# A change to a kernel

A Trainium2 kernel in raw Bass. Each change is traced through the code before it is run; then its result is given, and at the end why.

## The inputs

From the reference program:

~~~python
kernel_name = 'mk_xattn_ffn_d1_seqx_r2_4e2d91'
~~~

The reference program's inputs, by name, type and shape:

~~~text
x: float32 [8, 512, 2048]
ctx_4096: float32 [8, 512, 2048]
L0_xattn_Wt: float32 [512, 512]
L0_xattn_Wp: float32 [512, 512]
L0_xattn_Wg: float32 [512, 512]
L0_xattn_Wz: float32 [512, 64]
L0_xattn_gn_w: float32 [512]
L0_xattn_gn_b: float32 [512]
L0_ffn_up: float32 [16, 128, 512]
L0_ffn_down: float32 [16, 512, 128]
L0_ffn_perm: int32 [2048]
~~~

## The kernel

This version passes the check below. Parts that the changes do not touch are left out, as marked.

~~~python
from collections import Counter, defaultdict
from contextlib import ExitStack
import concourse.bass as bass
from concourse import mybir
F32 = mybir.dt.float32
F32R = mybir.dt.float32r
I32 = mybir.dt.int32
U32 = mybir.dt.uint32
ALU = mybir.AluOpType
ACT = mybir.ActivationFunctionType
AXIS = mybir.AxisListType
B = 8
C = 512
D = 2048
P = 128
NT = C // P
W = 512
NQ = D // W
ND = D // P
NM = 4
EPS = 1e-5
NRAW = 3
NFB = 6
TURN = [(15.9, 19.0, 22.3, 25.5)] + [(13.5, 17.7, 21.9, 26.1)] * 6
SBT = 5
CJ = 4
UPS = (0, 2, 3)
S_EARLY = ([(-1 + 0.2 * dt, 0.5 + 0.2 * dt) for dt in range(4)],
           [(2.0, 2.5), (2.25, 2.75), (3.0, 3.25), (3.5, 3.75)])
S_LOAD = (-13, -10, -7, -2.8, -1, 3.2, 4.8, 6.8)
YHEADS = {1: (8, 9), 2: (4, 5, 6, 7)}
S_FIRST = ((-5.9, -4.9, -3.9, -2.9), (-9.9, -7.9, -5.9, -3.9))
S_LATE = {4: 2.55, 5: 2.8, 6: 3.3, 7: 4.4}
def units(i):
    if i == 0:
        return []
    if i == 1:
        return [(h, [0]) for h in range(8, 16)]
    half = [8 * (i % 2) + h for h in range(8)]
    if i == 2:
        half = half[6:] + half[:6]
    ws = [(h, [i - 2, i - 1]) for h in half]
    if i == B - 1:
        rest = [8 * ((i + 1) % 2) + h for h in range(8)]
        ws = [(h, [i - 1]) for h in rest] + ws + [(h, [i]) for h in range(ND)]
    return ws
class Counts:
    def __init__(self):
        self.n = Counter()
        self.at = {}
    def up(self, signal, *key, sem=None, by=1):
        sem = sem or signal
        assert (signal, *key) not in self.at, (signal, key)
        self.n[sem] += by
        self.at[(signal, *key)] = (sem, self.n[sem])
        return (sem, self.n[sem])
    def dma(self, signal, *key, sem=None, count=1):
        return self.up(signal, *key, sem=sem, by=16 * count)
def plan():
    n = Counts()
    at, order, free, slot = n.at, [], {}, {}
# ... lines 62 to 64 left out
    def put(t, stage, *a):
        tasks.append((t, len(tasks), stage, a))
    def take(*buffers):
        return [t for k in buffers for t in held.pop(k, [])]
    def give(token, *buffers):
        for k in buffers:
            held[k].append(token)
    def ring(what, size):
        k = nxt[what] % size
        nxt[what] += 1
        return k
    def banks(k):
        return ("PP", k, 0), ("PP", k, 1)
    def parts(i):
        return (1, 2) if i == 0 or i % 2 else (2, 1)
    def s_half(i, dt):
        k = (dt + 2 * (i == 1)) % 4
        return ("R", 0 if k < 2 else parts(i)[0], k % 2)
    def y_unit(i, q):
        u, v = parts(i)
        return u if q % 2 else v
    def load_s(i, j):
        k = slot["s", i, j] = ring("raw", NRAW)
        free["s", i, j] = take(("raw", k))
        if (i, j) == (0, 0):
            n.dma("sfirst", count=2)
        n.dma("s", i, j, sem=f"raw{k}", count=2)
        order.append(("load_s", i, j))
    def s_hi(i, dt):
        free["shi", i, dt] = take(s_half(i, dt))
        slot["half", i, dt] = s_half(i, dt)[1:]
        give(n.up("shi", i, dt), ("raw", slot["s", i, dt // 2]))
        order.append(("s_hi", i, dt))
    def s_lo(i, dt):
        give(n.up("slo", i, dt), ("raw", slot["s", i, dt // 2]))
        order.append(("s_lo", i, dt))
    def s_mm(i, dt, c1):
        if dt == 0:
            free["sb", i, c1] = take(("PP", c1 // 2, c1 % 2))
        t = n.up("smm", i, dt, c1)
        if c1 == NT - 1:
            give(t, s_half(i, dt))
        order.append(("s_mm", i, dt, c1))
    def load_x(i, ct):
        free["x", i, ct] = take(("X", ct))
        n.dma("x", i, ct, sem=f"xin{ct}")
        order.append(("load_x", i, ct))
    def bn_x(i, ct, q):
        n.up("bn1", i, ct, q)
        order.append(("bn_x", i, ct, q))
    def aggr_x(i):
        for ct in range(NT):
            n.up("mv1", i, ct)
        free["nmu", i] = take(("nmu",))
        n.up("nmu", i)
        order.append(("aggr_x", i))
    def root_x(i):
        free["rs1", i] = take(("rs1",))
        n.up("ve1", i)
        n.up("rs1", i)
        order.append(("root_x", i))
    def load_c(i, q):
        k = slot["c", i, q] = ring("raw", NRAW)
        free["c", i, q] = take(("raw", k))
        n.dma("c", i, q, sem=f"raw{k}")
        order.append(("load_c", i, q))
    def y_hi(i, q):
        u = slot["y", i, q] = y_unit(i, q)
        free["yhi", i, q] = take(("R", u, 0), ("R", u, 1))
        give(n.up("yhi", i, q), ("raw", slot["c", i, q]))
        order.append(("y_hi", i, q))
    def y_lo(i, q):
        give(n.up("ylo", i, q), ("raw", slot["c", i, q]))
        order.append(("y_lo", i, q))
    def row_c(i, q, ct):
        if (q, ct) == (0, 0):
            free["cs", i] = take(("FB", CJ))
        t = n.up("cs", i, q, ct)
        give(t, ("raw", slot["c", i, q]))
        if (q, ct) == (NQ - 1, NT - 1):
            give(t, ("FB", CJ))
        order.append(("row_c", i, q, ct))
    def add_c(i, q, ct):
        give(n.up("xc", i, q, ct), ("raw", slot["c", i, q]))
        order.append(("add_c", i, q, ct))
    def sum_c(i):
        free["scol", i] = take(("scol",))
        n.up("sst", i, 0)
        n.up("sst", i, 1)
        order.append(("sum_c", i))
    def store_sum(i):
        give(n.dma("vs", i), ("scol",))
        order.append(("store_sum", i))
    def spread_sum(i):
        free["sb", i] = take(("FB", SBT))
        n.dma("sb", i, sem="sbt")
        order.append(("spread_sum", i))
    def s_fix(i, c1):
        t = n.up("sfix", i, c1)
        if c1 == NT - 1:
            give(t, ("FB", SBT), ("nmu",))
        order.append(("s_fix", i, c1))
    def s_evh(i, c1):
        if c1 == 0:
            free["sev", i] = take(("R", 0, 0), ("R", 0, 1))
        t = n.up("sevh", i, c1)
        give(t, ("PP", c1 // 2, c1 % 2))
        order.append(("s_evh", i, c1))
    def s_evl(i, c1):
        t = n.up("sevl", i, c1)
        give(t, ("PP", c1 // 2, c1 % 2))
        if c1 == NT - 1:
            give(t, ("rs1",))
        order.append(("s_evl", i, c1))
    def y_mm(i, q, ot):
        free["y", i, q, ot] = take(("PP", 2 + ot // 2, ot % 2))
        t = n.up("ymm", i, q, ot)
        if ot == NT - 1:
            give(t, ("R", slot["y", i, q], 0), ("R", slot["y", i, q], 1))
        order.append(("y_mm", i, q, ot))
    def y_ev(i, q, pr):
        free["z", i, q, pr] = take(("Z", q, 2 * pr), ("Z", q, 2 * pr + 1))
        give(n.up("yev", i, q, pr), *banks(2 + pr))
        order.append(("y_ev", i, q, pr))
    def bn_y(i, q, ot):
        n.up("bny", i, q, ot)
        order.append(("bn_y", i, q, ot))
    def aggr_y(i):
        free["mvy", i] = take(("mvy",))
        for ot in range(NT + 1):
            n.up("mvy", i, ot)
        order.append(("aggr_y", i))
    def load_wph(i):
        free["wphl", i] = take(("HX",))
        n.dma("wphl", i)
        order.append(("load_wph", i))
    def load_wpl(i):
        u = parts(i)[1]
        free["wpll", i] = take(("R", u, 0), ("R", u, 1))
        n.dma("wpll", i)
        order.append(("load_wpl", i))
    def load_wg(i):
        if i == 0:
            n.dma("wg", 0, sem="wg0")
        else:
            k = slot["wg", i] = slot["c", i, 3] if i < 3 else ring("raw", NRAW)
            free["wg", i] = take(("raw", k))
            n.dma("wg", i, sem=f"raw{k}")
        order.append(("load_wg", i))
    def v_mm(i, ot):
        free["v", i, ot] = take(("PP", ot // 2, ot % 2))
        t = n.up("vmm", i, ot)
        if ot == NT - 1:
            u = parts(i)[1]
            give(t, ("HX",), ("R", 0, 0), ("R", 0, 1))
            give(t, *([("R", u, 0), ("R", u, 1)] if i else [("G", 0), ("G", 1)]))
        order.append(("v_mm", i, ot))
    def v_att(i, ot):
        if ot == 0:
            free["att", i] = take(("att",))
        t = n.up("att", i, ot)
        give(t, ("PP", ot // 2, ot % 2))
        if ot == NT - 1:
            give(t, *([("raw", slot["wg", i])] if i else [("SM", 0), ("SM", 1)]))
        order.append(("v_att", i, ot))
    def g_bank(i):
        return (3, 1) if i == 0 else (1, 1)
    def g_mean_mm(i):
        free["gm", i] = take(("PP", *g_bank(i)))
        give(n.up("gmm", i, 0), ("att",))
        order.append(("g_mean_mm", i))
    def g_mean(i):
        for what in ("gm", "diff", "square", "sum", "att"):
            t = n.up("gst", i, what)
        order.append(("g_mean", i))
    def g_var_mm(i):
        n.up("gmm", i, 1)
        order.append(("g_var_mm", i))
    def g_var_a(i):
        give(n.up("gst", i, "va"), ("PP", *g_bank(i)))
        n.up("gst", i, "vaa")
        order.append(("g_var_a", i))
    def g_root(i):
        n.up("gpw", i, 0)
        n.up("gpw", i, 1)
        order.append(("g_root", i))
    def g_var_b(i):
        free["A", i] = take(("A",))
        free["bc", i] = take(("bc",))
        for what in ("r", "A", "mA", "bc"):
            n.up("gst", i, what)
        order.append(("g_var_b", i))
    def mean_x1(i):
        free["nm1", i] = take(("nm1",))
        t = [n.up("nm1", i, k) for k in range(2)]
        give(t[0], ("mvy",))
        give(t[1], ("scol",))
        order.append(("mean_x1", i))
    def x1_piece(i, ct, hf):
        t = n.up("x1", i, ct, hf)
        give(t, ("X", ct))
        if (ct, hf) == (NT - 1, 1):
            give(t, ("A",))
        order.append(("x1_piece", i, ct, hf))
    def square_x1(i, ct, hf):
        k = 2 * ct + hf
        if k == 0:
            free["sq", i] = take(("sq",))
        if i < B - 1:
            free["sqj", i, k] = take(*banks(2 + k % 2))
        t = n.up("sq", i, ct, hf)
        if i < B - 1:
            give(t, *banks(2 + k % 2))
        order.append(("square_x1", i, ct, hf))
    def sum_sq(i):
        free["vr", i] = take(("vr",))
        give(n.up("vr", i), ("sq",))
        order.append(("sum_sq", i))
    def root_x1(i):
        free["sd", i] = take(("sd",))
        for k in range(3):
            t = n.up("rs2", i, k)
            if k == 0:
                give(t, ("vr",))
        order.append(("root_x1", i))
    def shift_x1(i):
        free["nm2", i] = take(("nm2",))
        n.up("nm2", i)
        t = n.up("mb", i)
        give(t, ("bc",), ("nm1",))
        order.append(("shift_x1", i))
    def store_sd(i):
        give(n.dma("vq", i, count=8), ("sd",))
        order.append(("store_sd", i))
    def spread_sd(i):
        free["sm", i] = take(("SM", i % 2))
        n.dma("sdmb", i, sem=f"sdmb{i % 2}")
        order.append(("spread_sd", i))
    def xln2(i, ct):
        t = n.up("xln2", i, ct)
        if ct == NT - 1:
            give(t, ("nm2",))
        order.append(("xln2", i, ct))
    def turn(i, q, ct):
        if ct == 0:
            if i < B - 1:
                fb, sm = [("FB", k) for k in range(4)], [("SM", k) for k in range(2)]
                slot["tb", i, q] = sm if i == 0 and q % 2 else fb
            else:
                slot["tb", i, q] = [("raw", ring("raw", NRAW))]
            free["tb", i, q] = take(*slot["tb", i, q])
        t = n.up("tr", i, q, ct)
        give(t, ("Z", q, ct))
        order.append(("turn", i, q, ct))
    def store_x(i, q):
        give(n.dma("xg", i, q, sem=f"xg{q}", count=4), *slot["tb", i, q])
        order.append(("store_x", i, q))
    def raw_w(h):
        for i in YHEADS:
            if h in YHEADS[i]:
                return [("raw", slot["c", i, 1 + YHEADS[i].index(h) // 2])]
        k = 4 if h in (2, 3) else 2 * (h % 2)
        return [("FB", k), ("FB", k + 1)]
    def load_raw(h):
        sem = f"rh{h}" if h in YHEADS[1] + YHEADS[2] else f"rw{2 if h in (2, 3) else h % 2}"
        free["rw", h] = take(*raw_w(h))
        n.dma("rw", h, sem=sem, count=2)
        slot["rw", h] = raw_w(h)[0], sem
        order.append(("load_raw", h))
    def w_hi(h):
        k = h % 2
        free["wsp", h] = take(("WW", k, 0), ("WW", k, 1))
        give(n.up("whi", h), *raw_w(h))
        order.append(("w_hi", h))
    def w_lo(h):
        give(n.up("wlo", h), *raw_w(h))
        order.append(("w_lo", h))
    def keep_w(h):
        give(n.dma("wk", h, sem=f"wk{h % 2}"), ("WW", h % 2, 0), ("WW", h % 2, 1))
        order.append(("keep_w", h))
    def load_w(w, h, j):
        k = w % 2
        free["w", w, j] = take(("WW", k, j))
        n.dma("w", w, j, sem=f"w{k}{j}")
        order.append(("load_w", w, h, j))
    def gather(f, b, h):
        k = f % NFB
        free["g", f] = take(("FB", k))
        n.dma("g", f, sem=f"fb{k}")
        order.append(("gather", f, b, h))
    def g_hi(f, b):
        free["ghi", f] = take(("G", f % 2))
        n.up("ghi", f)
        order.append(("g_hi", f, b))
    def g_lo(f, b):
        n.up("glo", f)
        order.append(("g_lo", f, b))
    def resid(f, b):
        n.up("rmul", f)
        give(n.up("radd", f), ("SM", b % 2))
        order.append(("resid", f, b))
    def up_mm(f, p, k, w):
        slot["up", f, p] = k
        free["up", f, p] = take(*banks(k))
        t = n.up("up", f, p)
        give(t, ("WW", w % 2, 0))
        if p:
            give(t, ("G", f % 2))
        order.append(("up_mm", f, p, w))
    def gelu(f, p, kk, i):
        s = kk % 3
        buf = ("HX",) if s == 2 else ("R", parts(i)[0], s)
        slot["h", f, p] = buf
        free["h", f, p] = take(buf)
        n.up("hhi", f, p)
        n.up("gelu", f, p)
        order.append(("gelu", f, p))
    def h_lo(f, p):
        give(n.up("hlo", f, p), *banks(slot["up", f, p]))
        order.append(("h_lo", f, p))
    def dn_mm(f, p, w):
        if p == 0:
            free["dn", f] = take(("PP", 1, f % 2))
        t = n.up("dn", f, p)
        give(t, slot["h", f, p], ("WW", w % 2, 1))
        order.append(("dn_mm", f, p, w))
    def add_r(f):
        give(n.up("rr", f), ("PP", 1, f % 2))
        order.append(("add_r", f))
    def scatter(f, b, h):
        k = f % NFB
        give(n.dma("sc", f, sem=f"sc{k}"), ("FB", k))
        order.append(("scatter", f, b, h))
    def constants():
        n.up("half", 0)
        n.up("half", 1)
        for k in range(3):
            n.up("avg", k)
        n.up("bd0")
        order.append(("constants",))
    def load_setup():
        n.dma("wt")
        for g in range(2 * NT):
            n.dma("wz", g)
        for what in ("perm", "gw", "gb"):
            n.dma(what)
        order.append(("load_setup",))
    def load_wp():
        k = slot["wp"] = ring("raw", NRAW)
        free["wp"] = take(("raw", k))
        n.dma("wp", sem=f"raw{k}")
        order.append(("load_wp",))
    def wp_hi():
        give(n.up("wph"), ("raw", slot["wp"]))
        order.append(("wp_hi",))
    def wp_lo():
        give(n.up("wpl"), ("raw", slot["wp"]))
        order.append(("wp_lo",))
    def keep_wp():
        give(n.dma("wpk", count=2), ("HX",), ("G", 0), ("G", 1))
        order.append(("keep_wp",))
    def fold_mm():
        for pr in range(2):
            t = n.up("wc", pr)
        for q in range(NQ):
            for ct in range(NT):
                give(t, ("Z", q, ct))
        order.append(("fold_mm",))
    def fold_hi(pr):
        n.up("wch", pr)
        order.append(("fold_hi", pr))
    def fold_lo(pr):
        give(n.up("wcl", pr), *banks(2 + pr))
        order.append(("fold_lo", pr))
    put(-20, constants)
    put(3.2, load_setup)
    put(5.3, load_wp)
    put(8.0, wp_hi)
    put(8.1, wp_lo)
    put(9.5, keep_wp)
    put(9.5, fold_mm)
    for pr in range(2):
        put(10.5 + 0.1 * pr, fold_hi, pr)
        put(10.7 + 0.1 * pr, fold_lo, pr)
    for k, h in enumerate((10, 11, 12, 13, 14, 15, 0, 1, 2, 3)):
        t = 20 + 2.2 * k if k < 8 else 4.5 * k + 1
        put(t, load_raw, h)
        put(t + 4, w_hi, h)
        put(t + 4.1, w_lo, h)
        put(t + 4.2, keep_w, h)
    base = [0, 36, 88] + [88 + 68 * k for k in range(1, B - 2)]
    f = 0
    w = 0
    w_used = {}
    kept = []
    for i in range(B):
        s0 = base[i]
        y0, v0, f0 = s0 + 16, s0 + 32, s0 + 36
        first = i == 0
        late = 1.0 if i == 1 else 0
        for k, h in enumerate(YHEADS.get(i, ())):
            put(y0 + (3.6, 5.6)[k // 2] + late, load_raw, h)
            put(y0 + 8.0 + 1.8 * k + late, w_hi, h)
            put(y0 + 8.1 + 1.8 * k + late, w_lo, h)
            put(y0 + 8.2 + 1.8 * k + late, keep_w, h)
        for j in range(8):
            put(s0 + (S_LOAD[j] if i > 1 else (-14, -10, -8)[j] if i and j < 3 else 2 * j - (5 if i or j else 10)), load_s, i, j)
        for dt in range(ND):
            t = s0 + (dt - 2.6 if i < 2 else S_FIRST[i > 2][dt] if dt < 4 else S_LATE.get(dt, dt - 2.6))
            put(t, s_hi, i, dt)
            put(t + 0.2, s_lo, i, dt)
            for c1 in range(NT):
                put(s0 + (dt + 0.25 * c1 if i < 2 or dt > 3 else S_EARLY[c1 // 2][dt][c1 % 2]), s_mm, i, dt, c1)
        for q in range(NQ):
            for ct in range(NT):
                t = s0 + 6 + 2.1 * ct + 0.4 * q + (1.9 if ct == 3 else 0)
                t = 10.4 + 1.4 * ct + 0.22 * q if first else s0 + 10 + 1.9 * ct + 0.45 * q if i == 1 else t
                put(t, bn_x, i, ct, q)
        if first:
            for ct in range(NT):
                put(5.4 + 1.7 * ct, load_x, i, ct)
        put(y0 + 2.2, aggr_x, i)
        put(y0 + 2.3, root_x, i)
        for q, t in enumerate((s0 + 9, s0 + 11, s0 + 13, y0 + 1.5 + late)):
            put(t, load_c, i, q)
        put(y0 + (9 if 0 < i < 3 else 4.2), load_wg, i)
        for q, t in enumerate((y0 - 3, y0 + 0.4, y0 + 4.3, y0 + 8.3)):
            put(t, y_hi, i, q)
            put(t + 0.2, y_lo, i, q)
        for q, t in enumerate((y0 - 1, y0 + 1.2, y0 + 2.6, y0 + 4.6)):
            for ct in range(NT):
                put(t + 0.25 * ct + late, row_c, i, q, ct)
                put(y0 - 1.5 + 2.4 * q + 0.5 * ct + late, add_c, i, q, ct)
        put(y0 + 5.8 + late, sum_c, i)
        put(y0 + 5.9 + late, store_sum, i)
        put(y0 + 7.6 + late, spread_sum, i)
        for c1 in range(NT):
            put(y0 + 11.3 + (0.6 if i < 2 else 0) + 0.6 * c1, s_fix, i, c1)
            put(y0 + 11.5 + (0.6 if i < 2 else 0) + 0.6 * c1, s_evh, i, c1)
            put(y0 + 12.2 + (0.6 if i < 2 else 0) + 0.6 * c1, s_evl, i, c1)
        for q in range(NQ):
            for ot in range(NT):
                put(y0 + 4 * q + ot, y_mm, i, q, ot)
            for pr in range(2):
                t = y0 + 4 * q + 2 * pr + 2
                put(t, y_ev, i, q, pr)
                for e in range(2):
                    put(t + 0.6 + 0.5 * e, bn_y, i, q, 2 * pr + e)
        if i:
            put(y0 + 1, load_wph, i)
            put(y0 + 12.1, load_wpl, i)
        for ot in range(NT):
            put(v0 + ot + (0.5 if i and ot == NT - 1 else 0), v_mm, i, ot)
            put(v0 + ot + (1.4 if i and ot == NT - 1 else 0.95), v_att, i, ot)
        put(v0 + 3.4, aggr_y, i)
        put(f0 + 1.2, g_mean_mm, i)
        put(f0 + 1.25, g_mean, i)
        put(f0 + 2.3, g_var_mm, i)
        put(f0 + 2.35, g_var_a, i)
        put(f0 + 2.4, g_root, i)
        put(f0 + (3.9 if first else 5.25), g_var_b, i)
        last = i == B - 1
        for k in range(8):
            ct, hf = k // 2, k % 2
            t = f0 + 5 + 0.8 * k if first else f0 + 3.25 + 2 * (k + 2) if last else base[i + 1] - 0.3 + 0.95 * k
            put(t, x1_piece, i, ct, hf)
            put(t + (1.2 if last else 0.9), square_x1, i, ct, hf)
            if hf and not last:
                put(t + 0.1, load_x, i + 1, ct)
        put(f0 + (4.1 if first else 5.26), mean_x1, i)
        e = f0 + 12 if first else f0 + 22.8 if last else base[i + 1] + 8.6
        put(e, sum_sq, i)
        put(e + 0.1, root_x1, i)
        put(e + 0.9, shift_x1, i)
        put(e + 1.2, store_sd, i)
        put(f0 + 43 if last else f0 + 29.5 if i == 0 else e + 5, spread_sd, i)
        for ct in range(NT):
            put(e + 1.1 + (0.6 if first else 1.8 if last else 0.9) * ct, xln2, i, ct)
        for q in range(NQ):
            t = base[i + 1] + TURN[i][q] if not last else e + 5.8 + 2.6 * q
            for ct in range(NT):
                put(t + (0.6 if last else 0.25) * ct, turn, i, q, ct)
            put(t + (3 if last else 1.3), store_x, i, q)
        ws = units(i)
        gs = [(b, h, x) for x, (h, bs) in enumerate(ws) for b in bs]
        end = len(gs)
        for g, (b, h, x) in enumerate(gs):
            lead = f0 + 2 * g
            put(max(lead - 6.5, v0 - 4 + 0.1 * g if i < 3 else v0 - 3 if g == 0 else v0 - 1), gather, f, b, h)
            put(lead - (2.45 if g else 3.0), g_hi, f, b)
            put(lead - (2.1 if g else 2.8), g_lo, f, b)
            put(lead - 2.05, resid, f, b)
            for p in range(2):
                kk = 2 * g + p
                left = 2 * end - kk
                tu = f0 + (kk - 1 if kk else -1)
                td = f0 + kk + 1.5
                if left < 3:
                    td = f0 + 2 * end + (-0.5 * left if last else (1.5, 0)[left - 1])
                put(tu, up_mm, f, p, UPS[(kk - 2 * end) % 3], w + x)
                put(tu + 0.6, gelu, f, p, kk, i)
                put(tu + 1.2, h_lo, f, p)
                put(td, dn_mm, f, p, w + x)
                w_used[w + x] = (tu + 0.55, td + 0.55)
            put(td + 0.45, add_r, f)
            put(td + 0.6, scatter, f, b, h)
            f += 1
        for x, (h, bs) in enumerate(ws):
            for j in range(2):
                if x < 2 and i < 3:
                    kept.append((w + x, j, h))
                    continue
                t = w_used[w + x - 2][j] if w + x > 1 else 0
                t = max(t, y0 + 7 + 2 * x) if x < 2 else t
                put(t, load_w, w + x, h, j)
        w += len(ws)
    for t, _, stage, a in sorted(tasks, key=lambda t: t[:2]):
        stage(*a)
    for x, j, h in kept:
        at["w", x, j] = at["wlo", h]
    return order, at, free, slot, n.n
class Passed:
    def __init__(self, engine, sems):
        self.engine, self.sems, self.seen = engine, sems, {}
    def wait_ge(self, sem, value):
        if self.seen.get(sem, 0) < value:
            self.seen[sem] = value
            self.engine.wait_ge(self.sems[sem], value)
def build(nc, *args):
    with ExitStack() as ctx:
        build_in(nc, ctx, *args)
def build_in(nc, ctx, x, cx, xT, cT, Wt, WpT, Wg, WzT, gnw, gnb, up, down, perm, outs):
    def sb(name, shape, dt=F32):
        return ctx.enter_context(nc.sbuf_tensor(name, shape, dt))
    def f32(ap):
        return ap.bitcast(F32)
    order, at, free, slot, total = plan()
    S = {name: ctx.enter_context(nc.semaphore("s_" + name)) for name in total}
    PP = [ctx.enter_context(nc.psum_tensor(f"PP{k}", [P, 2, 512], F32)) for k in range(4)]
    X = sb("X", [P, NT, D])
    Z = sb("Z", [P, NT, D])
    R = [sb(f"R{k}", [P, 8, 512], F32R) for k in range(3)]
    HX = sb("HX", [P, 4, 512], F32R)
    RAW = [sb(f"RAW{k}", [P, 4, 512]) for k in range(NRAW)]
    WC = sb("WC", [P, 2, NT, C], F32R)
    WW = [sb(f"WW{k}", [P, 4, 512], F32R) for k in range(2)]
    GG = sb("GG", [P, 4, 512], F32R)
    G = [GG[:, 2 * k:2 * k + 2, :] for k in range(2)]
    FB = sb("FB", [P, NFB, 512])
    SMM = sb("SMM", [P, 4, 512])
    SM = [SMM[:, 2 * k:2 * k + 2, :] for k in range(2)]
# ... lines 616 to 618 left out
    gb = sb("gb", [P, NT])
    half = sb("half", [P, 2, NT])
    bn1 = sb("bn1", [P, NT, NQ * 6])
    bny = sb("bny", [P, NT, NQ * 6])
    mv1 = sb("mv1", [P, NT, 2])
    mvy = sb("mvy", [P, NT, 2])
# ... lines 625 to 629 left out
    nmu = sb("nmu", [P, NT])
    nm2 = sb("nm2", [P, NT])
    sxc = sb("sxc", [P, NT, NQ])
    scol = sb("scol", [P, 2, NT])
    sd = sb("sd", [P, 2, NT])
# ... lines 635 to 638 left out
    xg_d = [nc.dram_tensor(f"xg_scratch{b}", [D, C], F32, kind="Internal") for b in range(B)]
    w_d = nc.dram_tensor("w_scratch", [ND, P, 4, 512], F32, kind="Internal")
    wp_d = nc.dram_tensor("wp_scratch", [P, 8, 512], F32, kind="Internal")
    vs_d = nc.dram_tensor("vs_scratch", [B, C], F32, kind="Internal")
    vq_d = nc.dram_tensor("vq_scratch", [B, 2, C], F32, kind="Internal")
    def cols(k):
        return slice(k * W, (k + 1) * W)
    def part(k):
        return slice(k * P, (k + 1) * P)
    def raw_tile(h):
        name, k = slot["rw", h][0]
        return FB[:, k:k + 2, :] if name == "FB" else RAW[k][:, 2 * (h % 2):2 * (h % 2) + 2, :]
    def s_bank(c1):
        return PP[c1 // 2][:, c1 % 2, :]
    def s_tile(i, dt, lo):
        u, h = slot["half", i, dt]
        return R[u][:, 4 * h + 2 * lo:4 * h + 2 * lo + 2, :]
    def s_raw(i, dt):
        return RAW[slot["s", i, dt // 2]][:].rearrange("p (w t) c -> p w t c", w=2)[:, :, dt % 2, :]
    def h_tile(f, p, lo):
        name, *k = slot["h", f, p]
        if name == "HX":
            return HX[:, 2 * lo:2 * lo + 2, :]
        return R[k[0]][:, 4 * k[1] + 2 * lo:4 * k[1] + 2 * lo + 2, :]
    def wpl_unit(i):
        return R[2 if i % 2 else 1] if i else GG
    def wg_tile(i):
        return RAW[slot["wg", i]] if i else SMM
    def g_bank(i):
        return PP[3][:, 1, :] if i == 0 else PP[1][:, 1, :]
    def tb_tile(i, q):
        name, k = slot["tb", i, q][0]
        t = FB[:, 0:4, :] if name == "FB" else SMM[:] if name == "SM" else RAW[k][:]
        return t.rearrange("p a n -> p (a n)").rearrange("p (b c r) -> p b c r", b=16, c=4)
    def tb_part(i, q, r):
        return tb_tile(i, q)[32 * r:32 * r + 32].rearrange("j b c r -> j b (c r)")
    def xg_rows(i, q, r):
        return xg_d[i][cols(q), part(r)].rearrange("(b j) c -> j b c", j=32)
    def perm_of(h):
        return bass.IndirectOffsetOnAxis(ap=perm_sb[:, h:h + 1].bitcast(U32), axis=0)
    def tensor(eng):
        pe = Passed(eng, S)
        for stage, *a in order:
# ... lines 682 to 690 left out
            elif stage == "s_mm":
# ... lines 692 to 699 left out
                for j, (l, r) in enumerate(((xl, ch), (xh, cl), (xh, ch))):
                    t = eng.matmul(s_bank(c1), l[:, part(c1)], r, start=(dt == 0 and j == 0),
                                   stop=(dt == ND - 1 and j == 2))
                t.then_inc(S["smm"], 1)
            elif stage == "y_mm":
# ... lines 705 to 712 left out
                for ct in range(NT):
                    for j, (l, r) in enumerate(((1, 0), (0, 4), (0, 0))):
                        t = eng.matmul(PP[2 + ot // 2][:, ot % 2, :], WC[:, l, ct, part(ot)], u[:, r + ct, :],
                                       start=(ct == 0 and j == 0), stop=(ct == NT - 1 and j == 2))
                t.then_inc(S["ymm"], 1)
            elif stage == "v_mm":
# ... lines 719 to 725 left out
                for c1 in range(NT):
                    for j, (l, r) in enumerate(((wpl_unit(i), 0), (HX, 4), (HX, 0))):
                        t = eng.matmul(s_bank(ot), l[:, c1, part(ot)], R[0][:, r + c1, :],
                                       start=(c1 == 0 and j == 0), stop=(c1 == NT - 1 and j == 2))
                t.then_inc(S["vmm"], 1)
            elif stage == "g_mean_mm":
# ... lines 732 to 756 left out
            elif stage == "dn_mm":
# ... lines 758 to 765 left out
                for e in range(2):
                    mt = 2 * p + e
                    for j, (l, r) in enumerate(((3, 0), (2, 1), (2, 0))):
                        t = eng.matmul(PP[1][:, f % 2, :], wt[:, l, part(mt)], h_tile(f, p, r)[:, e, :],
                                       start=(mt == 0 and j == 0), stop=(mt == NM - 1 and j == 2))
                t.then_inc(S["dn"], 1)
    def scalar(eng):
        act = Passed(eng, S)
        for stage, *a in order:
# ... lines 775 to 783 left out
                act.wait_ge(*(at["s", i, dt // 2] if (i, dt) != (0, 0) else at["sfirst",]))
                for t in free["shi", i, dt]:
                    act.wait_ge(*t)
                eng.copy(s_tile(i, dt, 0), s_raw(i, dt)).then_inc(S["shi"], 1)
            elif stage == "y_hi":
                i, q = a
                act.wait_ge(*at["c", i, q])
                for t in free["yhi", i, q]:
                    act.wait_ge(*t)
                eng.copy(R[slot["y", i, q]][:, 0:4, :], RAW[slot["c", i, q]][:]).then_inc(S["yhi"], 1)
            elif stage == "row_c":
                i, q, ct = a
                act.wait_ge(*at["c", i, q])
                if (q, ct) == (0, 0):
                    for t in free["cs", i]:
                        act.wait_ge(*t)
                else:
                    act.wait_ge(*at["cs", i, q - (ct == 0), (ct - 1) % NT])
                eng.activation(FB[:, CJ, :], RAW[slot["c", i, q]][:, ct, :], ACT.Identity, scale=1.0,
                               accum_out=sxc[:, ct, q:q + 1]).then_inc(S["cs"], 1)
            elif stage == "y_ev":
                i, q, pr = a
                act.wait_ge(*at["ymm", i, q, 2 * pr + 1])
                for t in free["z", i, q, pr]:
                    act.wait_ge(*t)
                eng.copy(Z[:, 2 * pr:2 * pr + 2, cols(q)], PP[2 + pr][:]).then_inc(S["yev"], 1)
            elif stage == "s_evh":
                i, c1 = a
                act.wait_ge(*at["sfix", i, c1])
                act.wait_ge(*at["rs1", i])
                if c1 == 0:
                    for t in free["sev", i]:
                        act.wait_ge(*t)
                eng.activation(R[0][:, c1, :], s_bank(c1), ACT.Identity,
                               scale=rs[:, 0, c1:c1 + 1]).then_inc(S["sevh"], 1)
            elif stage == "square_x1":
                i, ct, hf = a
                k = 2 * ct + hf
                cs = slice(hf * 1024, (hf + 1) * 1024)
                act.wait_ge(*at["nm1", i, 1])
                act.wait_ge(*at["x1", i, ct, hf])
                if k == 0:
                    for t in free["sq", i]:
                        act.wait_ge(*t)
                if i < B - 1:
                    for t in free["sqj", i, k]:
                        act.wait_ge(*t)
                    junk = PP[2 + k % 2][:].rearrange("p a n -> p (a n)")
                else:
                    junk = X[:, ct, cs]
                eng.activation(junk, Z[:, ct, cs], ACT.Square, bias=nm1[:, 1, ct:ct + 1], scale=1.0,
                               accum_out=sq[:, ct, hf:hf + 1]).then_inc(S["sq"], 1)
            elif stage == "xln2":
                i, ct = a
                act.wait_ge(*at["rs2", i, 1])
                act.wait_ge(*at["nm2", i])
                act.wait_ge(*at["x1", i, ct, 1])
                eng.activation(Z[:, ct, :], Z[:, ct, :], ACT.Identity, bias=nm2[:, ct:ct + 1],
                               scale=rs[:, 1, ct:ct + 1]).then_inc(S["xln2"], 1)
            elif stage == "g_hi":
                f, b = a
                act.wait_ge(*at["g", f])
                for t in free["ghi", f]:
                    act.wait_ge(*t)
                eng.copy(G[f % 2][:, 0, :], FB[:, f % NFB, :]).then_inc(S["ghi"], 1)
            elif stage == "gelu":
                f, p = a
                act.wait_ge(*at["up", f, p])
                for t in free["h", f, p]:
                    act.wait_ge(*t)
                pp = PP[slot["up", f, p]]
                eng.activation(h_tile(f, p, 0), pp[:], ACT.Gelu).then_inc(S["hhi"], 1)
                eng.activation(pp[:], pp[:], ACT.Gelu).then_inc(S["gelu"], 1)
    def vector(eng):
        dve = Passed(eng, S)
        for stage, *a in order:
            if stage == "constants":
                eng.memset(half[:, 0, :], -0.5).then_inc(S["half"], 1)
                eng.memset(half[:, 1, :], 0.5).then_inc(S["half"], 1)
                eng.memset(avg[:], 0.0).then_inc(S["avg"], 1)
                dve.wait_ge(*at["avg", 0])
                eng.memset(avg[0:64, 0:64], 1.0 / 64).then_inc(S["avg"], 1)
                eng.memset(avg[64:128, 64:128], 1.0 / 64).then_inc(S["avg"], 1)
                eng.memset(Z[:, 0, 1024:1536], 0.0).then_inc(S["bd0"], 1)
            elif stage == "fold_lo":
                pr = a[0]
                dve.wait_ge(*at["wch", pr])
                eng.tensor_tensor(WC[:, 1, 2 * pr:2 * pr + 2, :], PP[2 + pr][:],
                                  f32(WC[:, 0, 2 * pr:2 * pr + 2, :]), ALU.subtract).then_inc(S["wcl"], 1)
            elif stage == "bn_x":
                i, ct, q = a
                dve.wait_ge(*at["x", i, ct])
                eng.bn_stats(bn1[:, ct, 6 * q:6 * q + 6], X[:, ct, cols(q)]).then_inc(S["bn1"], 1)
            elif stage == "aggr_x":
                i = a[0]
                dve.wait_ge(*at["bn1", i, NT - 1, NQ - 1])
                for t in free["rs1", i]:
                    dve.wait_ge(*t)
                for ct in range(NT):
                    eng.bn_aggr(mv1[:, ct, :], bn1[:, ct, :]).then_inc(S["mv1"], 1)
                dve.wait_ge(*at["mv1", i, NT - 1])
                for t in free["nmu", i]:
                    dve.wait_ge(*t)
                eng.tensor_scalar(nmu[:], mv1[:, :, 0], -1.0, None, ALU.mult).then_inc(S["nmu"], 1)
            elif stage == "s_lo":
                i, dt = a
                dve.wait_ge(*at["shi", i, dt])
                eng.tensor_tensor(s_tile(i, dt, 1), s_raw(i, dt), f32(s_tile(i, dt, 0)),
                                  ALU.subtract).then_inc(S["slo"], 1)
            elif stage == "y_lo":
                i, q = a
# ... lines 895 to 898 left out
            elif stage == "sum_c":
                i = a[0]
                dve.wait_ge(*at["cs", i, NQ - 1, NT - 1])
                dve.wait_ge(*at["mv1", i, NT - 1])
                for t in free["scol", i]:
# ... lines 904 to 927 left out
            elif stage == "aggr_y":
                i = a[0]
                dve.wait_ge(*at["bny", i, NQ - 1, NT - 1])
                for t in free["mvy", i]:
                    dve.wait_ge(*t)
# ... lines 933 to 948 left out
            elif stage == "g_mean":
# ... lines 950 to 958 left out
                eng.tensor_tensor(sm[:, 2, :], sm[:, 1, :], mvy[:, :, 1], ALU.add).then_inc(gst, 1)
                eng.tensor_scalar(sm[:, 3, :], gm[:, 0, :], 64.0, None, ALU.mult).then_inc(gst, 1)
            elif stage == "g_var_a":
                i = a[0]
# ... lines 963 to 968 left out
            elif stage == "g_var_b":
                i = a[0]
                gst = S["gst"]
                dve.wait_ge(*at["gpw", i, 1])
                eng.tensor_tensor(sm[:, 0, :], rs[:, 2, :], sm[:, 3, :], ALU.mult).then_inc(gst, 1)
                dve.wait_ge(*at["gst", i, "r"])
                dve.wait_ge(*at["gw",])
                for t in free["A", i]:
                    dve.wait_ge(*t)
                eng.tensor_tensor(sm[:, 5, :], sm[:, 0, :], gw[:], ALU.mult).then_inc(gst, 1)
                dve.wait_ge(*at["gst", i, "A"])
                eng.tensor_tensor(sm[:, 1, :], gm[:, 1, :], sm[:, 5, :], ALU.mult).then_inc(gst, 1)
                dve.wait_ge(*at["gst", i, "mA"])
                dve.wait_ge(*at["gb",])
                for t in free["bc", i]:
                    dve.wait_ge(*t)
                eng.tensor_tensor(bc[:], gb[:], sm[:, 1, :], ALU.subtract).then_inc(gst, 1)
            elif stage == "mean_x1":
                i = a[0]
                dve.wait_ge(*at["gst", i, "A"])
                for t in free["nm1", i]:
                    dve.wait_ge(*t)
                eng.tensor_tensor(nm1[:, 0, :], sm[:, 5, :], mvy[:, :, 0], ALU.mult).then_inc(S["nm1"], 1)
                dve.wait_ge(*at["nm1", i, 0])
                eng.scalar_tensor_tensor(out=nm1[:, 1, :], in0=scol[:, 0, :], scalar=-1.0 / D, in1=nm1[:, 0, :],
                                         op0=ALU.mult, op1=ALU.subtract).then_inc(S["nm1"], 1)
            elif stage == "x1_piece":
                i, ct, hf = a
                cs = slice(hf * 1024, (hf + 1) * 1024)
                dve.wait_ge(*at["gst", i, "A"])
                dve.wait_ge(*at["yev", i, NQ - 1, ct // 2])
                dve.wait_ge(*at["xc", i, NQ - 1, ct])
                eng.scalar_tensor_tensor(out=Z[:, ct, cs], in0=Z[:, ct, cs], scalar=sm[:, 5, ct:ct + 1],
                                         in1=X[:, ct, cs], op0=ALU.mult, op1=ALU.add).then_inc(S["x1"], 1)
            elif stage == "sum_sq":
                i = a[0]
                dve.wait_ge(*at["sq", i, NT - 1, 1])
                for t in free["vr", i]:
                    dve.wait_ge(*t)
                eng.tensor_reduce(vr[:], sq[:], AXIS.X, ALU.add).then_inc(S["vr"], 1)
            elif stage == "shift_x1":
                i = a[0]
                dve.wait_ge(*at["rs2", i, 1])
                dve.wait_ge(*at["nm1", i, 1])
                for t in free["nm2", i]:
                    dve.wait_ge(*t)
                eng.tensor_tensor(nm2[:], nm1[:, 1, :], rs[:, 1, :], ALU.mult).then_inc(S["nm2"], 1)
                for t in free["sd", i]:
                    dve.wait_ge(*t)
                dve.wait_ge(*at["gst", i, "bc"])
                eng.tensor_tensor(sd[:, 1, :], bc[:], nm1[:, 1, :], ALU.subtract).then_inc(S["mb"], 1)
            elif stage == "turn":
                i, q, ct = a
                dve.wait_ge(*at["xln2", i, ct])
                if ct == 0:
                    for t in free["tb", i, q]:
                        dve.wait_ge(*t)
                eng.transpose(tb_tile(i, q)[:, :, ct, :],
                              Z[:, ct, cols(q)].rearrange("p (b j) -> p b j", j=32)).then_inc(S["tr"], 1)
            elif stage == "g_lo":
                f, b = a
                dve.wait_ge(*at["ghi", f])
                eng.tensor_tensor(G[f % 2][:, 1, :], FB[:, f % NFB, :], f32(G[f % 2][:, 0, :]),
                                  ALU.subtract).then_inc(S["glo"], 1)
            elif stage == "h_lo":
                f, p = a
                dve.wait_ge(*at["gelu", f, p])
                eng.tensor_tensor(h_tile(f, p, 1), PP[slot["up", f, p]][:], f32(h_tile(f, p, 0)),
                                  ALU.subtract).then_inc(S["hlo"], 1)
            elif stage == "add_r":
                f = a[0]
                dve.wait_ge(*at["dn", f, 1])
                dve.wait_ge(*at["radd", f])
                eng.tensor_tensor(FB[:, f % NFB, :], PP[1][:, f % 2, :], FB[:, f % NFB, :],
                                  ALU.add).then_inc(S["rr"], 1)
    def gpsimd(eng):
        pool = Passed(eng, S)
        for stage, *a in order:
            if stage == "wp_lo":
                pool.wait_ge(*at["wph",])
                eng.tensor_tensor(GG[:], RAW[slot["wp"]][:], f32(HX[:]), ALU.subtract).then_inc(S["wpl"], 1)
            elif stage == "load_raw":
                h = a[0]
                for t in free["rw", h]:
                    pool.wait_ge(*t)
                eng.dma_start(raw_tile(h)[:, 0, :], up[h]).then_inc(S[slot["rw", h][1]], 16)
                eng.dma_start(raw_tile(h)[:, 1, :].rearrange("p (t d) -> p t d", t=NM),
                              down[h].rearrange("(t p) d -> p t d", p=P)).then_inc(S[slot["rw", h][1]], 16)
            elif stage == "w_hi":
                h = a[0]
                pool.wait_ge(*at["rw", h])
                for t in free["wsp", h]:
                    pool.wait_ge(*t)
                eng.tensor_copy(WW[h % 2][:, 0:4:2, :], raw_tile(h)).then_inc(S["whi"], 1)
            elif stage == "w_lo":
                h = a[0]
                k = h % 2
                pool.wait_ge(*at["whi", h])
                eng.tensor_tensor(WW[k][:, 1:4:2, :], raw_tile(h), f32(WW[k][:, 0:4:2, :]),
                                  ALU.subtract).then_inc(S["wlo"], 1)
            elif stage == "keep_w":
                h = a[0]
                pool.wait_ge(*at["wlo", h])
                eng.dma_start(w_d[h], f32(WW[h % 2][:])).then_inc(S[f"wk{h % 2}"], 16)
            elif stage == "root_x":
                i = a[0]
                pool.wait_ge(*at["mv1", i, NT - 1])
                eng.tensor_scalar(ve[:, 0, :], mv1[:, :, 1], EPS, None, ALU.add).then_inc(S["ve1"], 1)
                pool.wait_ge(*at["ve1", i])
                pool.wait_ge(*at["half", 1])
                for t in free["rs1", i]:
                    pool.wait_ge(*t)
                eng.tensor_tensor(rs[:, 0, :], ve[:, 0, :], half[:, 0, :], ALU.pow).then_inc(S["rs1"], 1)
            elif stage == "root_x1":
                i = a[0]
# ... lines 1084 to 1086 left out
                if i:
                    pool.wait_ge(*at["xln2", i - 1, NT - 1])
                eng.tensor_tensor(rs[:, 1, :], ve[:, 1, :], half[:, 0, :], ALU.pow).then_inc(S["rs2"], 1)
                for t in free["sd", i]:
                    pool.wait_ge(*t)
                eng.tensor_tensor(sd[:, 0, :], ve[:, 1, :], half[:, 1, :], ALU.pow).then_inc(S["rs2"], 1)
            elif stage == "g_root":
                i = a[0]
                pool.wait_ge(*at["gst", i, "vaa"])
                eng.tensor_scalar(ve[:, 2, :], sm[:, 4, :], EPS, None, ALU.add).then_inc(S["gpw"], 1)
                pool.wait_ge(*at["gpw", i, 0])
                eng.tensor_tensor(rs[:, 2, :], ve[:, 2, :], half[:, 0, :], ALU.pow).then_inc(S["gpw"], 1)
            elif stage == "gather":
                f, b, h = a
                for t in free["g", f]:
                    pool.wait_ge(*t)
                for q in range(NQ):
                    pool.wait_ge(*at["xg", b, q])
                pool.wait_ge(*at["perm",])
                eng.indirect_dma_start(out=FB[:, f % NFB, :], out_offset=None, in_=xg_d[b][:, :],
                                       in_offset=perm_of(h)).then_inc(S[f"fb{f % NFB}"], 16)
            elif stage == "add_c":
                i, q, ct = a
                pool.wait_ge(*at["c", i, q])
                pool.wait_ge(*at["x", i, ct])
                pool.wait_ge(*at["bn1", i, ct, NQ - 1])
                eng.tensor_tensor(X[:, ct, cols(q)], X[:, ct, cols(q)], RAW[slot["c", i, q]][:, ct, :],
                                  ALU.add).then_inc(S["xc"], 1)
# ... lines 1115 to 1124 left out
            elif stage == "scatter":
                f, b, h = a
                pool.wait_ge(*at["rr", f])
                eng.indirect_dma_start(out=outs[b][:, :], out_offset=perm_of(h), in_=FB[:, f % NFB, :],
                                       in_offset=None).then_inc(S[f"sc{f % NFB}"], 16)
    def sync(eng):
        sp = Passed(eng, S)
        for stage, *a in order:
# ... lines 1133 to 1151 left out
            elif stage == "load_s":
                i, j = a
                k = slot["s", i, j]
                for t in free["s", i, j]:
                    sp.wait_ge(*t)
                rows = slice(256 * j, 256 * (j + 1))
                if (i, j) == (0, 0):
                    for t, sem in enumerate((S["sfirst"], S[f"raw{k}"])):
# ... lines 1160 to 1172 left out
            elif stage == "load_c":
# ... lines 1174 to 1177 left out
                eng.dma_start(RAW[k][:], cx[i, :, cols(q)].rearrange("(t p) d -> p t d", p=P)).then_inc(
                    S[f"raw{k}"], 16)
            elif stage == "store_x":
                i, q = a
                sp.wait_ge(*at["tr", i, q, NT - 1])
                for r in range(4):
                    eng.dma_start(xg_rows(i, q, r), tb_part(i, q, r)).then_inc(S[f"xg{q}"], 16)
            elif stage == "load_wg":
                if a[0] == 0:
                    eng.dma_start(SMM[:], Wg.rearrange("(t p) o -> p t o", p=P)).then_inc(S["wg0"], 16)
# ... lines 1188 to 1246 left out
def kernel(x, ctx_4096, L0_xattn_Wt, L0_xattn_Wp, L0_xattn_Wg, L0_xattn_Wz, L0_xattn_gn_w, L0_xattn_gn_b,
# ... lines 1248 to 1260 left out
    for name, a in ins.items():
        a = np.ascontiguousarray(a)
        arrays["in_" + name] = a
        args.append(nc.dram_tensor("in_" + name, a.shape, mybir.dt.from_np(a.dtype), kind="ExternalInput").ap())
    args.append([nc.dram_tensor(f"out_{b}", (2048, 512), F32, kind="ExternalOutput").ap() for b in range(8)])
# ... lines 1266 to 1271 left out
~~~

## The check

Each version is built for the chip and then run in the instruction-level simulator with its race detector on. The run must end, and the outputs must be finite and agree with the reference within bounds. A version can fail by a data race, a semaphore race, a deadlock, NaN or inf, wrong values, a read of memory that it has not written, or a refusal by the build. The simulator fills memory that was never written with NaN and refuses most reads of bytes that still belong to an earlier tile. The race detector takes semaphore waits and drains, with what follows from them, as order. Queue order serves between TensorE's matmuls and transposes, except in the row-tile case below; on another engine it does not order a compute instruction's write after an earlier compute instruction's read, whatever the distance. It also counts as data races, when nothing orders them, two engines on one PSUM bank and 32-partition quadrant, reads included; two matmuls from different row tiles of one tiling mode into one bank and quadrant; and two Pool instructions in which different Q7 cores both read or both write the same 16 partitions, the cores being counted from each operand's start partition. A wait on an engine's compute instruction covers its earlier compute instructions. Most reads of SBUF or PSUM bytes last written under another tensor's name are refused, padding included.

## Change 1, to the kernel above

~~~diff
--- before.py
+++ after.py
@@ -447,7 +447,7 @@
         put(10.5 + 0.1 * pr, fold_hi, pr)
         put(10.7 + 0.1 * pr, fold_lo, pr)
     for k, h in enumerate((10, 11, 12, 13, 14, 15, 0, 1, 2, 3)):
-        t = 20 + 2.2 * k if k < 8 else 4.5 * k + 1
+        t = 20 + 2.2 * k + (1.4 if k > 5 else 0) if k < 8 else 4.5 * k + 2.5
         put(t, load_raw, h)
         put(t + 4, w_hi, h)
         put(t + 4.1, w_lo, h)
@@ -478,13 +478,13 @@
         for q in range(NQ):
             for ct in range(NT):
                 t = s0 + 6 + 2.1 * ct + 0.4 * q + (1.9 if ct == 3 else 0)
-                t = 10.4 + 1.4 * ct + 0.22 * q if first else s0 + 10 + 1.9 * ct + 0.45 * q if i == 1 else t
+                t = 10.4 + 1.4 * ct + 0.22 * q if first else s0 + 11 + 2.1 * ct + 0.5 * q if i == 1 else t
                 put(t, bn_x, i, ct, q)
         if first:
             for ct in range(NT):
                 put(5.4 + 1.7 * ct, load_x, i, ct)
-        put(y0 + 2.2, aggr_x, i)
-        put(y0 + 2.3, root_x, i)
+        put(y0 + 2.2 + late, aggr_x, i)
+        put(y0 + 2.3 + late, root_x, i)
         for q, t in enumerate((s0 + 9, s0 + 11, s0 + 13, y0 + 1.5 + late)):
             put(t, load_c, i, q)
         put(y0 + (9 if 0 < i < 3 else 4.2), load_wg, i)
@@ -494,7 +494,7 @@
         for q, t in enumerate((y0 - 1, y0 + 1.2, y0 + 2.6, y0 + 4.6)):
             for ct in range(NT):
                 put(t + 0.25 * ct + late, row_c, i, q, ct)
-                put(y0 - 1.5 + 2.4 * q + 0.5 * ct + late, add_c, i, q, ct)
+                put(y0 - 1.5 + 2.4 * q + 0.5 * ct + 2 * late, add_c, i, q, ct)
         put(y0 + 5.8 + late, sum_c, i)
         put(y0 + 5.9 + late, store_sum, i)
         put(y0 + 7.6 + late, spread_sum, i)
@@ -544,7 +544,7 @@
             t = base[i + 1] + TURN[i][q] if not last else e + 5.8 + 2.6 * q
             for ct in range(NT):
                 put(t + (0.6 if last else 0.25) * ct, turn, i, q, ct)
-            put(t + (3 if last else 1.3), store_x, i, q)
+            put(t + 3 if last else base[i + 1] + 28.3 if q == NQ - 1 else t + 1.3, store_x, i, q)
         ws = units(i)
         gs = [(b, h, x) for x, (h, bs) in enumerate(ws) for b in bs]
         end = len(gs)
~~~

### Trace

1. The diff, hunk by hunk.
   - Early `load_raw/w_hi/w_lo/keep_w`: heads 0 and 1 move by 1.4, heads 2 and 3 by 1.5. They touch FB pairs, WW and `rw*`/`wk*`.
   - `bn_x` for i=1 is respaced (X, bn1). `aggr_x` and `root_x` for i=1 move by 1 (mv1, nmu, ve, rs).
   - `add_c` for i=1 moves by 1 more (`2 * late`). It reads RAW, writes X and increments `xc`.
   - `store_x` with q=3 and i<7 moves to `base[i + 1] + 28.3` (FB or SM, `xg3`).
   Times set both queue order and dependencies, because `take` pops only tokens that `give` recorded earlier in sorted order.

2. Do the early heads still find their buffers free? Loads for heads 0, 1, 2, 3 fall at 34.6, 36.8, 38.5, 43.0. Head 0 uses FB0/1, released by `w_lo(14)` at 32.9. Head 1 uses FB2/3, released by `w_lo(15)` at 35.1. Head 2 uses FB4/5, whose row_c and spread uses for i=0 end before 30. Head 3 reuses FB4/5 after `w_lo(2)` at 42.6. Head 3's own `w_lo` is at 47.1, before `row_c(1,0,0)` at 52. WW parity: `keep_w` at 38.8, 41.0, 42.7, 47.2 alternates slots, and each `take` of a slot follows the previous `keep_w` of the same parity. `give(n.up("wlo", h), *raw_w(h))` closes the buffer reuse.

3. Does `aggr_x(1)` still follow its statistics? With s0=36, `bn_x` runs from 47 to 47+6.3+1.5=54.8. `aggr_x(1)` is at 55.2 and `root_x(1)` at 55.3. `load_x(1,ct)` falls at 41.9, 43.5, 45.1, 46.7, so it precedes them. The Pool `add_c(1,0,3)` at 54.0 waits for `bn1(1,3,3)`. The vector work ahead of that, the first turn group of i=0 at 51.9, needs `xln2(0)`, which does not depend on this later add. `sum_c(1)` at 58.8 comes after the aggregation. No cycle appears.

4. Does the delayed `store_x` still release its tile in time? For i=0, q=3 uses SM: turns 61.5 to 62.25, store 64.3, `spread_sd(0)` at 72-36+29.5=65.5. For i=1 the store is at 116.3, and the first gather of i=2 is at max(117.5, 116)=117.5. From i=3 the first gather is at base+29.5 against a store at base+28.3. `give(n.dma("xg", ...), *slot["tb", i, q])` therefore still precedes each take.

5. Now `add_c` for i=1, y0=52: times are 50.5+2.4q+0.5ct+2.
   - q=0: 52.5 to 54.0.
   - q=1: 54.9 to 56.4. Heads 8 and 9 load into `slot["c",1,1]` at 52+3.6+1=56.6, so the last token (56.4) is taken, with 0.2 to spare.
   - q=2: 57.3 to 58.8.
   - q=3: 59.7, 60.2, 60.7, 61.2.

6. Who takes the q=3 slot? `k = slot["wg", i] = slot["c", i, 3] if i < 3`, then `free["wg", i] = take(("raw", k))`, scheduled by `put(y0 + (9 if 0 < i < 3 else 4.2), load_wg, i)`: for i=1 at 61.0. Before the change the last add was at 60.2; now `add_c(1,3,3)` sorts at 61.2, after the take. Tokens held at 61.0 are yhi (60.3), ylo (60.5), cs (58.35 last) and `xc(1,3,0..2)`. The `xc(1,3,3)` token is given too late to be in `free["wg",1]`.

7. Does some other wait supply the order? The `load_wg` branch for i>0 is left out; the plan's list for it lacks the needed value. Neither `spread_sum(1)` at 60.6 nor `store_sum(1)` depends on this add in the plan. `x1_piece(1,...)`, which waits for `xc`, comes near 88. In the Pool queue `w_hi(8)` at 61.0 and `w_lo(8)` at 61.1 stand between `add_c(1,3,2)` and `add_c(1,3,3)`, and `xc(1,3,2)` says nothing about the last add, which comes after it. In the other direction, `add_c` waits for `at["c",1,3]`, not for the Wg load.

8. The pair left unordered is the DMA writing Wg into `RAW[k]` and the Pool read `RAW[slot["c", i, q]][:, ct, :]` with ct=3. In the plan no wait joins these two accesses. For i=2, `late` is 0: last add at 111.2, `load_wg(2)` at 113, which is ordered.

9. Forecast: the Wg load for i=1 overwrites a slot whose last reader has no token in its wait list. The missing edge is fixed by the sorted plan, whatever the timing. Wrong values in X could follow, but the race detector would meet the unordered accesses first. The other moves close.

Verdict before the run: it fails with a data race (chance of passing: 4 in 100).

### Result

The version failed with a data race.

~~~text
RaceCondition: Single-core race (core 0)
READ(RAW0) without proper synchronization with prior op WRITE(RAW0) that updates s_raw0 to 224, but this READ only waited on s_raw0 >= 208. The prior op is SDMA packets on HWDGE queue of SP (qSPDynamicHW) engines 0,1,2,3,4,5,6,7,8,9,10,11,12,13,14,15 (#91 on engine 0).
Prior Instruction I-290 :  SP DMACopy wait:S[s_xc]>=31 out=[dt.float32@RAW0_set:[[2048, 128], [512, 4], [1, 512]]] in=[dt.float32@in_Wg_set:[[512, 128], [65536, 4], [1, 512]]] queue=qSPDynamicHW mode=Copy oob_is_err=True cce_op=AluOpType.bypass single_packet=False ant_dge_precooked=True  update:S[s_raw0]+=16
Current Instruction I-15456 :  PL TensorTensor out=[dt.float32@X_set+7680:[[8192, 128], [1, 512]]] in=[dt.float32@X_set+7680:[[8192, 128], [1, 512]], dt.float32@RAW0_set+1536:[[2048, 128], [1, 512]]] op=AluOpType.add  update:S[s_xc]++1
~~~

## Trying a fix

Step 6 already found the fault: `load_wg(1)` at 61.0 precedes `add_c(1,3,3)` at 61.2. I-290's `s_xc` wait of 31 is 16 adds of i=0 plus 15 of i=1; I-15456 is add 32, reading `RAW0`. The load must wait for 32, so it is planned later; the shifted adds stay.

~~~diff
--- before.py
+++ after.py
@@ -488,5 +488,5 @@
         for q, t in enumerate((s0 + 9, s0 + 11, s0 + 13, y0 + 1.5 + late)):
             put(t, load_c, i, q)
-        put(y0 + (9 if 0 < i < 3 else 4.2), load_wg, i)
+        put(y0 + (9 if 0 < i < 3 else 4.2) + late, load_wg, i)
         for q, t in enumerate((y0 - 3, y0 + 0.4, y0 + 4.3, y0 + 8.3)):
             put(t, y_hi, i, q)
~~~

`load_wg(1)` sorts at 62.0, so its take includes the token of `add_c(1,3,3)` and the wait rises to 32. `w_hi(8)`, `w_lo(8)` and `keep_w(8)` ahead of that add do not need Wg, so no cycle appears. The load still precedes `load_wpl(1)` at 64.1 and `v_att(1,0)` at 68.95, and no ring index moves for i=1. The remaining risk is a second fault from the moved stores or heads, whose printed times close. Chance of passing: 91 in 100.

The patched version passed the check.

The run bears out that the missing wait was the fault. That the load now waits for increment 32 is read from the plan, as its branch for i>0 is left out. The patched version was not run on a chip. For i=2 `late` is 0, so `load_wg(2)` keeps its time and needs no repair. The patch gives up one unit of planned lead for the Wg load of i=1; all hunks of the change stay, though no run tested any of them alone. `keep_w(8)` shares the add's planned time of 61.2, so its place ahead rests on that tie.

## Why change 1 failed

The rule comes from the plan code: a slot's overwrite waits only for readers whose tokens were given before its `take`, so the last reader must sort ahead of the load unless some other wait orders the two. Before the change `add_c(1,3,3)` sorted at 60.2, ahead of the take at 61.0, and its token was in the list.

A chip would be exposed too: once `xc` reaches 31 nothing printed holds the DMA back for the last add, and with `w_hi(8)` and `w_lo(8)` ahead of the add, Wg can replace context data before the add reads it (not run).

The trace in hindsight. The forecast was right, by the right cause, and step 6 decided it. Step 7 left one doubt, because the `load_wg` branch for i>0 is left out; the message settles it, since the DMA waited only for the add before the last. It also shows that the reverse order is absent, as step 7 read from `at["c",1,3]`. The patched version passed with every other hunk in place, which agrees with the forecast's claim that the other moves close.

To carry over. Where waits are collected by popping tokens in sorted time order, moving a reader later calls for comparing its last trip's time with the next `take` of the same slot, including takes that name the slot indirectly, as `slot["wg", i] = slot["c", i, 3]` does.
